# A change to a kernel

A Trainium2 kernel in raw Bass. Each change is traced through the code before it is run; then its result is given, and at the end why.

## The inputs

From the reference program:

~~~python
kernel_name = 'mk_sandwich_d1_jaxref_r4_cb061b'
_drawn_inputs = setup_inputs
def setup_inputs(seed: int=0):
    np.random.seed(seed)
    _w = jnp.asarray
    def _L0_attn_setup():
        import jax, jax.numpy as jnp
        import numpy as np
        import math
        DIM = 256
        HEADS = 16
        HEAD_DIM = DIM // HEADS
        B, N = (1, 1024)
        key = jax.random.key(seed)
        k1, k2, k3, k4 = jax.random.split(key, 4)
        content = jax.random.normal(k1, (B, N, DIM), dtype=jnp.float32)
        Wq = jnp.eye(DIM, dtype=jnp.float32) + 0.02 * jax.random.normal(k2, (DIM, DIM), dtype=jnp.float32)
        Wk = jnp.eye(DIM, dtype=jnp.float32) + 0.02 * jax.random.normal(k3, (DIM, DIM), dtype=jnp.float32)
        Wv = jnp.eye(DIM, dtype=jnp.float32) + 0.02 * jax.random.normal(k4, (DIM, DIM), dtype=jnp.float32)
        return {'content': content, 'Wq': Wq, 'Wk': Wk, 'Wv': Wv}
    _L0_attn_in = _L0_attn_setup()
    def _L0_ffn_setup():
        import jax, jax.numpy as jnp
        import numpy as np
        B, S, D = (4, 512, 256)
        E, K = (8, 2)
        DFF = 4 * D
        key = jax.random.key(seed)
        k1, k2, k3, k4 = jax.random.split(key, 4)
        x = jax.random.normal(k1, (B, S, D), dtype=jnp.float32)
        router_w = jax.random.normal(k2, (D, E), dtype=jnp.float32) * (1.0 / np.sqrt(D))
        w_fc = jax.random.normal(k3, (E, D, DFF), dtype=jnp.float32) * (1.0 / np.sqrt(D))
        w_proj = jax.random.normal(k4, (E, DFF, D), dtype=jnp.float32) * (1.0 / np.sqrt(DFF))
        return {'x': x, 'router_w': router_w, 'w_fc': w_fc, 'w_proj': w_proj}
    _L0_ffn_in = _L0_ffn_setup()
    _d = {'L0_attn_content': _L0_attn_in['content'], 'L0_attn_Wq': _L0_attn_in['Wq'], 'L0_attn_Wk': _L0_attn_in['Wk'], 'L0_attn_Wv': _L0_attn_in['Wv'], 'L0_ffn_router_w': _L0_ffn_in['router_w'], 'L0_ffn_w_fc': _L0_ffn_in['w_fc'], 'L0_ffn_w_proj': _L0_ffn_in['w_proj']}
    _x0 = _d['L0_attn_content']
    _d['L0_attn_content'] = jax.random.normal(jax.random.fold_in(jax.random.key(seed), 1), (4, 1024, 256), dtype=_x0.dtype)
    del _x0
    return _d
def setup_inputs(seed=0):
    import zlib
    import numpy as np
    out = dict(_drawn_inputs(seed))
    spreads = {}
    factors = {}
    for name, (base, spread) in spreads.items():
        noise = np.random.default_rng([zlib.crc32(name.encode()), seed]).standard_normal(out[name].shape)
        drawn = base * np.exp(spread * noise) if base else spread * noise
        out[name] = jnp.asarray(drawn.astype(out[name].dtype))
    for name, factor in factors.items():
        out[name] = (out[name] * factor).astype(out[name].dtype)
    return out
~~~

## The kernel

This version passes the check below. Parts that the changes do not touch are left out, as marked.

~~~python
import concourse.bass as bass
from concourse import mybir
from contextlib import ExitStack
def sandwich(nc, x_d, wq_d, wk_d, wv_d, router_d, wfc_d, wproj_d, out_d):
    F32, BF16, I32, U32 = mybir.dt.float32, mybir.dt.bfloat16, mybir.dt.int32, mybir.dt.uint32
    ACT = mybir.ActivationFunctionType
    ALU = mybir.AluOpType
    AX = mybir.AxisListType
    ds = bass.ds
    P = 128
    NB, N, D = x_d.shape
    H, DH = 16, D // 16
    KC = D // P
    QT = N // P
    NH = NB * H
    TT = NB * QT
    E, _, FF = wfc_d.shape
    FC = FF // P
    TOPK = 2
    NT = TT * TOPK + E - 1
    REG = NB * N + P
    CT = 512
    TPC = CT // P
    CPB = N // CT
    TERMS = 6
    SROWS = TERMS * DH
    Q_SCALE = DH ** -0.5
    EPS = 1e-5
    WSTEP = KC * FF
    assert WSTEP == FC * D and CPB == 2 and N == 1024
    qk_d = nc.dram_tensor("qk_parts", [2, 3, NB * D, N], BF16, kind="Internal").ap()
# ... lines 32 to 36 left out
    with ctx:
        def sb(name, shape, dt=F32):
            return ctx.enter_context(nc.sbuf_tensor(name, shape, dt))
        def sem(name):
            return ctx.enter_context(nc.semaphore(name))
        wfc = sb("wfc", [P, E * WSTEP])
        arena = sb("arena", [P, E * WSTEP])
# ... lines 44 to 62 stand in the diff
            pa, pb = yx_f, x1_f
        else:
            pa = sb("pa", [P, 32 * KB])[:, :]
            pb = sb("pb", [P, 16 * KB])[:, :]
# ... lines 67 to 73 left out
        o = 12 * KB
        resid = [pb[:, o + s * CT:o + (s + 1) * CT] for s in range(2)]
        ident = sb("ident", [P, P])
        stats = sb("stats", [P, 2, TPC, 6])
        mv = sb("mv", [P, 2, TPC, 2])
# ... lines 79 to 86 stand in the diff
        mres = sb("mres", [P, 2, QT])
        zero8 = sb("zero8", [P, QT])
# ... lines 89 to 93 left out
        causal = sb("causal", [P, P])
# ... lines 95 to 97 left out
        po_sb = rt[:, 0:N]
# ... lines 99 to 127 left out
        first, valid, rowf = [rt[0:1, i * NT:(i + 1) * NT] for i in range(3)]
# ... lines 129 to 152 left out
        def bk(i):
            return ps[:, i, :]
        s_w = sem("s_w")
        s_ident = sem("s_ident")
        s_const = sem("s_const")
# ... lines 158 to 169 left out
        s_p3 = sem("s_p3")
        s_st = [sem(f"s_st{g}") for g in range(4)]
# ... lines 172 to 182 stand in the diff
        s_ex = sem("s_ex")
        s_vc = sem("s_vc")
        s_ST = sem("s_ST")
        s_expB = sem("s_expB")
        s_mask = sem("s_mask")
        s_pv = sem("s_pv")
# ... lines 189 to 196 stand in the diff
        s_pad = sem("s_pad")
        s_xin = sem("s_xin")
# ... lines 199 to 237 left out
        s_std3 = sem("s_std3")
        s_o = sem("s_o")
# ... lines 240 to 303 stand in the diff
            if NB > 2:
                with eng.Fori(1, NB - 1) as b:
                    for cc in range(CPB):
                        step(b, cc, True)
            if NB > 1:
                for cc in range(CPB):
                    step(NB - 1, cc, cc + 1 < CPB)
        @block.sync
        def _(sp):
            for s in range(CPB):
                sp.dma_start(xc[s], x_t[:, s * TPC:(s + 1) * TPC, :]).then_inc(s_x[s], 16)
            for w, src in enumerate((wq_d, wk_d, wv_d)):
                sp.dma_start(wqkv[:, w], src.rearrange("(k p) d -> p k d", p=P)).then_inc(s_w, 16)
            sp.dma_start(router[:, :, :], router_d.rearrange("(k p) e -> p k e", p=P)).then_inc(s_w, 16)
            def store_parts(b, cc):
                c = CPB * b + cc
                for g in range(4):
                    sp.wait_ge(s_p3, 4 * c + g + 1)
                    ty, cg = divmod(g, KC)
                    sp.dma_start(qk_d[ty, :, ds(b * D + cg * P, P), cc * CT:(cc + 1) * CT]
                                 .rearrange("s r t -> r s t"), parts[g]).then_inc(s_st[g], 16)
            def load_next(b, cc):
                sp.wait_ge(s_xt, KC * (CPB * b + cc + 1))
                sp.dma_start(xc[cc], x_t[:, ds((CPB * (b + 1) + cc) * TPC, TPC), :]).then_inc(s_x[cc], 16)
            if NB > 1:
                with sp.Fori(0, NB - 1) as b:
                    for cc in range(CPB):
# ... lines 331 to 370 stand in the diff
                             wproj_d[e].rearrange("(c p) d -> p c d", p=P)).then_inc(s_wp, 16)
            sp.wait_ge(s_pad, 1)
            sp.wait_ge(s_zero, 2)
            with sp.Fori(0, E) as e:
                at = sp.value_load(pad[0:1, ds(e, 1)], min_val=0, max_val=E * REG - P)
                sp.dma_start(xs_d[ds(at, P), :], zero).then_inc(s_xsz, 16)
            def fetch(t, s):
                at = sp.value_load(row[0:1, ds(t, 1)], min_val=0, max_val=E * REG - P)
                sp.dma_start(xslot[s], xs_d[ds(at, P), :]).then_inc(s_xs[s], 16)
            sp.wait_ge(s_tab, 1)
            sp.wait_ge(s_xsz, 16 * E)
            sp.wait_ge(s_sc, 16 * TT * TOPK)
            for s in range(2):
                fetch(s, s)
            def store_tile(t, s):
                sp.wait_ge(s_yo, t + 1)
                sp.dma_start(ys_d[ds(t * P, P), :], yslot[s]).then_inc(s_ys[s], 16)
# ... lines 388 to 400 left out
            with sp.Fori(0, TT // NG) as g:
                for j in range(NG):
                    sp.wait_ge(s_o, NG * g + j + 1)
                    sp.dma_start(out_t[:, ds(NG * g + j, 1), :], ct[j][:, 1:2, :]).then_inc(s_out[j], 16)
            for j in range(NG):
                sp.wait_ge(s_out[j], 16 * TT // NG)
        @block.gpsimd
        def _(pool):
            pool.memset(ident[:, :], 0.0).then_inc(s_const, 1)
            pool.memset(lower[:, :], 1.0).then_inc(s_const, 1)
            pool.memset(tle[:, :, :], 1.0).then_inc(s_const, 1)
            pool.memset(ones[:, :], 1.0).then_inc(s_const, 1)
            pool.memset(causal[:, :], 1.0).then_inc(s_const, 1)
# ... lines 414 to 423 stand in the diff
            pool.iota(region[:, :], [[REG, E]], base=0, channel_multiplier=0,
                      allow_small_or_imprecise_dtypes=True).then_inc(s_const, 1)
            pool.iota(thr[:, :], [[P, TT]], base=0, channel_multiplier=0,
# ... lines 427 to 433 stand in the diff
                               base=0, pattern=[[1, P]], channel_multiplier=-1).then_inc(s_const, 1)
            pool.affine_select(out=causal[:, :], in_=causal[:, :], compare_op=ALU.is_ge, fill=0.0, base=0,
                               pattern=[[1, P]], channel_multiplier=-1).then_inc(s_const, 1)
            pool.affine_select(out=identb[:, :], in_=identb[:, :], compare_op=ALU.not_equal, fill=1.0,
# ... lines 438 to 444 stand in the diff
            pool.affine_select(out=tle[:, :, :], in_=tle[:, :, :], compare_op=ALU.is_ge, fill=0.0,
                               base=0, pattern=[[1, E], [-1, E]], channel_multiplier=0).then_inc(s_const, 1)
            def split(b, cc):
                for g in range(4):
                    n = 4 * (CPB * b + cc) + g
                    pool.wait_ge(s_p2, n + 1)
                    pool.tensor_tensor(parts[g][:, 2, :], resid[g % 2], parts[g][:, 1, :],
                                       ALU.subtract).then_inc(s_p3, 1)
# ... lines 453 to 464 stand in the diff
                        pool.tensor_tensor(parts_[:, 0, :], nm, zero8[:, :], ALU.add).then_inc(s_sp, 1)
                        pool.wait_ge(s_sp, 4 * h + 1)
                        pool.tensor_tensor(mres[:, s, :], nm, parts_[:, 0, :], ALU.subtract).then_inc(s_sp, 1)
                        pool.wait_ge(s_sp, 4 * h + 2)
                        pool.tensor_tensor(parts_[:, 1, :], mres[:, s, :], zero8[:, :], ALU.add).then_inc(s_sp, 1)
# ... lines 470 to 495 stand in the diff
            pool.memset(zero, 0.0).then_inc(s_zero, 1)
            def add_x1(g):
                pool.wait_ge(s_y2, g + 1)
                pool.tensor_tensor(x1[:, g * TPC:(g + 1) * TPC, :], x1[:, g * TPC:(g + 1) * TPC, :],
                                   yx[:, g * TPC:(g + 1) * TPC, :], ALU.add).then_inc(s_add, 1)
# ... lines 501 to 526 left out
        def _(act):
# ... lines 528 to 536 left out
            def project(b, cc, nxt):
                c = CPB * b + cc
                for g in range(4):
# ... lines 540 to 542 left out
                    wait_pos(act, s_st[g], 16 * c)
                    nc.scalar.mul(parts[g][:, 0, :], bk(2 + g), Q_SCALE if g < KC else 1.0).then_inc(s_p1, 1)
                if nxt:
                    copy_xn(c + 1, 1 - cc)
                for j in range(2):
                    act.wait_ge(s_v, 2 * c + j + 1)
                    for t in range(2):
                        i = TPC * cc + 2 * j + t
                        dst = v_sb.rearrange("p (b h i d) -> p b h i d", b=NB, h=H, i=QT)[:, ds(b, 1), :, i, :]
                        ins = nc.scalar.copy(dst, bk(6 + j)[:, t * D:(t + 1) * D]
                                             .rearrange("p (b h d) -> p b h d", b=1, h=H))
                    ins.then_inc(s_ve, 1)
            root_c(0, 0)
            copy_xn(0, 0)
# ... lines 557 to 588 stand in the diff
            def root_y(g):
                act.wait_ge(s_vary, g + 1)
# ... lines 591 to 594 left out
            def copy_x2(g):
                for kc in range(KC):
                    act.wait_ge(s_x2t, KC * g + kc + 1)
                    nc.scalar.copy(x2T[:, kc, :], bk(kc)).then_inc(s_x2e, 1)
# ... lines 599 to 633 left out
        def _(pe):
# ... lines 635 to 644 left out
            def project(b, cc, nxt):
# ... lines 646 to 648 left out
                for g in range(4):
                    wait_pos(pe, s_res, 4 * c + g - 3)
                    ty, cg = divmod(g, KC)
# ... lines 652 to 657 left out
                for j in range(2):
                    wait_pos(pe, s_ve, 2 * c + j - 1)
                    for t in range(2):
                        for kc in range(KC):
                            ins = nc.tensor.matmul(bk(6 + j)[:, t * D:(t + 1) * D],
                                                   xnT[cc][:, kc, (2 * j + t) * P:(2 * j + t + 1) * P],
                                                   wqkv[:, 2, kc, :], start=(kc == 0), stop=(kc == KC - 1))
                    ins.then_inc(s_v, 1)
            turn(0, 0)
# ... lines 667 to 736 stand in the diff
                pe.wait_ge(s_x2, g + 1)
                for kc in range(KC):
                    wait_pos(pe, s_x2e, KC * g + kc - 1)
                    for t in range(TPC):
                        ins = nc.tensor.transpose(bk(kc)[:, t * P:(t + 1) * P],
                                                  yx[:, g * TPC + t, kc * P:(kc + 1) * P], ident[:, :])
                    ins.then_inc(s_x2t, 1)
                pe.wait_ge(s_x2e, KC * (g + 1))
# ... lines 745 to 751 left out
            def count(g):
# ... lines 753 to 756 left out
                for t in range(g * TPC, (g + 1) * TPC):
                    ins = nc.tensor.matmul(rank[:, t + 1:TT + 1, :], ones[:, :],
                                           oh_bf[:, t, :].unsqueeze(1).to_broadcast([P, TT - t, E]),
                                           start=False, stop=(t == TT - 1), skip_group_check=True)
# ... lines 761 to 763 left out
            for g in range(1, G):
                count(g - 1)
# ... lines 766 to 772 stand in the diff
                for kc in range(KC):
                    ins = nc.tensor.transpose(bk(0)[:, kc * P:(kc + 1) * P], xslot[s][:, kc * P:(kc + 1) * P],
                                              ident[:, :])
                ins.then_inc(s_mt, 1)
            def first_product(t, off):
                pe.wait_ge(s_me, t + 1)
                for hf in range(2):
                    wait_pos(pe, s_ge, 2 * t + hf - 1)
# ... lines 781 to 785 left out
            def transpose_h(t):
                for hf in range(2):
                    pe.wait_ge(s_ge, 2 * t + hf + 1)
                    wait_pos(pe, (s_hea, s_hed)[hf], t)
# ... lines 790 to 826 left out
        def _(dve):
# ... lines 828 to 855 left out
            def project(b, cc, nxt):
                c = CPB * b + cc
                for g in range(4):
# ... lines 859 to 864 left out
                    nc.vector.scalar_tensor_tensor(out=resid[g % 2], in0=bk(2 + g),
                                                   scalar=Q_SCALE if g < KC else 1.0, in1=parts[g][:, 0, :],
                                                   op0=ALU.mult, op1=ALU.subtract).then_inc(s_res, 1)
                    dve.wait_ge(s_res, 4 * c + g + 1)
                    wait_pos(dve, s_st[g], 16 * c)
                    nc.vector.tensor_copy(parts[g][:, 1, :], resid[g % 2]).then_inc(s_p2, 1)
                if nxt:
                    copy_xn(c + 1, 1 - cc)
            stats_c(0, 0, 16)
            apply_c(0, 0)
            copy_xn(0, 0)
# ... lines 876 to 924 stand in the diff
            G = TT // TPC
            def rows(buf, g):
                return [buf[:, ds(g * TPC + t, 1), :] for t in range(TPC)]
            def stats_y(g):
                ln_stats(rows(yx, g), 0, TPC, s_bny, CH * g, s_vary)
            def apply_y(g):
                dve.wait_ge(s_stdy, g + 1)
                ln_apply(rows(yx, g), rows(yx, g), 0, TPC, s_bny, CH * (g + 1)).then_inc(s_y2, 1)
# ... lines 933 to 935 left out
            def apply_x(g):
                dve.wait_ge(s_stdx, g + 1)
                ln_apply(rows(yx, g), rows(x1, g), 1, TPC, s_bnx, CH * (g + 1)).then_inc(s_x2, 1)
# ... lines 939 to 980 left out
            def group(g, third, fourth):
# ... lines 982 to 984 left out
                apply_x(g - 1)
                if third:
# ... lines 987 to 993 stand in the diff
                group(g, g >= 2, False)
            if G > 3:
                with dve.Fori(3, G) as g:
# ... lines 997 to 1124 left out
def kernel(**inputs):
# ... lines 1126 to 1131 left out
    for name in _INS:
        a = _np.ascontiguousarray(inputs[name])
        arrays[f"in_{name}"] = a
        args.append(nc.dram_tensor(f"in_{name}", a.shape, _mybir.dt.from_np(a.dtype), kind="ExternalInput").ap())
    shape = inputs[_INS[0]].shape
    args.append(nc.dram_tensor("out_0", shape, _mybir.dt.float32, kind="ExternalOutput").ap())
# ... lines 1138 to 1140 left out
~~~

## The check

Each version is built for the chip and then run in the instruction-level simulator with its race detector on. The run must end, and the outputs must be finite and agree with the reference within bounds. A version can fail by a data race, a semaphore race, a deadlock, NaN or inf, wrong values, a read of memory that it has not written, or a refusal by the build. The simulator fills memory that was never written with NaN and refuses most reads of bytes that still belong to an earlier tile.

## Change 1, to the kernel above

~~~diff
--- before.py
+++ after.py
@@ -44,19 +44,24 @@
         yx = sb("yx", [P, TT, D])
         x1 = sb("x1", [P, TT, D])
         KB = 256
+        GH = 4
+        NSL = 3
+        VW = DH + 1
+        GQK = GH * 2 * KB
         v_sb = arena[:, 0:NH * QT * DH]
         a0 = NH * QT * DH
-        qs = [arena[:, a0 + s * 2 * KB:a0 + (s + 1) * 2 * KB].bitcast(BF16) for s in range(4)]
-        a0 += 8 * KB
-        ks = [arena[:, a0 + s * 2 * KB:a0 + (s + 1) * 2 * KB].bitcast(BF16) for s in range(4)]
-        a0 += 8 * KB
-        NET = 6
-        et_sb = [arena[:, a0 + s * 512:a0 + (s + 1) * 512] for s in range(NET)]
-        a0 += NET * 512
-        VW = DH + 1
-        vh = [arena[:, a0 + s * QT * VW:a0 + (s + 1) * QT * VW].rearrange("p (i d) -> p i d", d=VW) for s in range(2)]
-        a0 += 2 * QT * VW
-        assert a0 <= E * WSTEP
+        slots = [arena[:, a0:a0 + 2 * GQK], arena[:, a0 + 2 * GQK:a0 + 4 * GQK], wfc[:, 6 * WSTEP:8 * WSTEP]]
+        assert a0 + 4 * GQK <= E * WSTEP and 2 * GQK == 2 * WSTEP
+        qs = [sl[:, 0:GQK].bitcast(BF16).rearrange("p (h n) -> p h n", h=GH) for sl in slots]
+        ks = [sl[:, GQK:2 * GQK].bitcast(BF16).rearrange("p (h n) -> p h n", h=GH) for sl in slots]
+        NET = 3
+        w0 = 2 * WSTEP
+        et_sb = [wfc[:, w0 + s * GH * 512:w0 + (s + 1) * GH * 512].rearrange("p (h q) -> p h q", h=GH)
+                 for s in range(NET)]
+        w0 += NET * GH * 512
+        vh = [wfc[:, w0 + s * GH * QT * VW:w0 + (s + 1) * GH * QT * VW].rearrange("p (h i d) -> p h i d", h=GH, d=VW)
+              for s in range(NSL)]
+        assert w0 + NSL * GH * QT * VW <= 6 * WSTEP
         yx_f = yx[:, :, :].rearrange("p t d -> p (t d)")
         x1_f = x1[:, :, :].rearrange("p t d -> p (t d)")
         if NB == 4:
@@ -79,8 +84,7 @@
         std = sb("std", [P, 2, TPC])
         rstd = sb("rstd", [P, 2, TPC])
         negmax = sb("negmax", [P, 2, QT])
-        den = sb("den", [P, 4, QT])
-        den_u = sb("den_u", [P, 4, QT])
+        den = sb("den", [P, NSL, GH, QT])
         den_t = sb("den_t", [P, QT, 4])
         rden = sb("rden", [P, QT, 4])
         mparts = sb("mparts", [P, 2, 3, QT], BF16)
@@ -172,11 +176,10 @@
         s_v = sem("s_v")
         s_ve = sem("s_ve")
         s_wfc = sem("s_wfc")
-        s_ld = [sem(f"s_ld{i}") for i in range(4)]
+        s_ld = [sem(f"s_ld{i}") for i in range(NSL)]
         s_S = sem("s_S")
         s_max = sem("s_max")
         s_exp = sem("s_exp")
-        s_denc = sem("s_denc")
         s_sp = sem("s_sp")
         s_mtp = sem("s_mtp")
         s_mtc = sem("s_mtc")
@@ -189,8 +192,8 @@
         s_poz = sem("s_poz")
         s_poc = sem("s_poc")
         s_T4 = sem("s_T4")
-        s_oc = sem("s_oc")
-        s_nc = sem("s_nc")
+        s_dt = sem("s_dt")
+        s_rc = sem("s_rc")
         s_norm = sem("s_norm")
         s_zero = sem("s_zero")
         s_xsz = sem("s_xsz")
@@ -240,64 +243,81 @@
         s_out = [sem(f"s_out{i}") for i in range(NG)]
         s_warm = sem("s_warm")
         block = ctx.enter_context(nc.Block())
-        U = 4 * QT
-        NGR = NH // 4
-        LAG_M, LAG_E, LAG_B, LAG_P = 9, 10, 12, 14
-        STEP_C, STEP_T, STEP_N, TAIL = (10, 13), (12, 16), (12, 16), 19
-        STEP_D = 2 * QT + 2
+        U = GH * QT
+        NGR = NH // GH
         MROW = 96
         MR = 3 * QT
-        assert SROWS == MROW and N == 1024
-        chunks = []
-        for i in range(QT):
-            for q0, q1 in ((i * P, 512), (max(i * P, 512), N)):
-                if q0 < q1:
-                    chunks.append((i, q0, q1 - q0, len(chunks)))
-        NC = len(chunks)
-        of_tile = {i: [ch for ch in chunks if ch[0] == i] for i in range(QT)}
-        assert NC % NET == 0
+        assert SROWS == MROW and N == 1024 and NGR == 16 and QT == 8
+        S_ORDER = (0, 7, 6, 1, 2, 5, 4, 3)
+        BURSTS = ((0, 0), (0, 1), (7, 1), (1, 0), (1, 1), (6, 1), (2, 0), (2, 1), (5, 1), (3, 0), (3, 1), (4, 1))
+        NBU = len(BURSTS)
+        NCH = NBU * GH
+        LAG_M, LAG_E, LAG_B, LAG_P = 9, 10, 4, 2
+        def extent(b):
+            i, hf = BURSTS[b]
+            q0 = max(i * P, hf * 512)
+            return q0, (hf + 1) * 512 - q0
+        def diagonal(b):
+            i, hf = BURSTS[b]
+            return hf == i // 4
+        NDG = sum(diagonal(b) for b in range(NBU))
+        weight = [130 + extent(b)[1] for b in range(NBU) for _ in range(GH)]
+        at_chunk = [U + LAG_B + U * sum(weight[:c]) // sum(weight) for c in range(NCH)]
+        at_mask = [at_chunk[GH * b + GH - 1] for b in range(NBU)]
+        at_burst = [x + LAG_P for x in at_mask]
+        ends = [max(b for b in range(NBU) if BURSTS[b][1] == hf) for hf in range(2)]
+        at_poc = [at_burst[b] + 1 for b in ends]
+        at_turn = [x + 2 for x in at_poc]
+        at_m = [QT * hl + LAG_M for hl in range(GH)]
+        at_parts = [QT * hl + QT for hl in range(GH)]
+        at_ex = [QT * hl + LAG_E for hl in range(GH)]
+        AT_VH = U - 2
+        def due(at, k):
+            return [(n, x // U) for n, x in enumerate(at) if x % U == k]
         events = []
         for k in range(U):
-            if k in STEP_T:
-                events.append(("t", k, -4, STEP_T.index(k)))
-            if (k - LAG_M) % QT == 0:
-                events.append(("m", k, (k - LAG_M) // QT, 0))
-            for ch in of_tile[(k - LAG_B) % QT]:
-                events.append(("s", k, (k - LAG_B) // QT, ch[3]))
+            events += [("t", b, back) for b, back in due(at_turn, k)]
+            events += [("m", hl, back) for hl, back in due(at_m, k)]
+            events += [("s", c, back) for c, back in due(at_chunk, k)]
         assert len(events) % 2 == 0
-        at_event = {ev: n for n, ev in enumerate(events)}
-        def ebank(kind, k, hl, c):
-            return 4 + at_event[(kind, k, hl, c)] % 2
-        def free_bank(pe, p, first, tail, ev):
-            n = at_event[ev] - 2
+        at_event = {ev[:2]: n for n, ev in enumerate(events)}
+        def ebank(kind, n):
+            return 4 + at_event[(kind, n)] % 2
+        def live(p, back):
+            return not isinstance(p, int) or 0 <= p - back < NGR
+        def free_bank(pe, p, kind, n):
+            m, pp = at_event[(kind, n)] - 2, p
             while True:
-                back, m = (1, n + len(events)) if n < 0 else (0, n)
-                kind, _, hl, c = events[m]
-                if first and back:
-                    return
-                if not back and not live(hl, first, tail):
-                    n -= 2
+                if m < 0:
+                    m, pp = m + len(events), pp - 1
+                    if isinstance(pp, int) and pp < 0:
+                        return
+                what, c, back = events[m]
+                if not live(pp, back):
+                    m -= 2
                     continue
-                h = 4 * p + hl - 4 * back
-                if kind == "m":
-                    pe.wait_ge(s_mtc, h + 1)
-                elif kind == "s":
-                    pe.wait_ge(s_expB, NC * h + c + 1)
+                g = pp - back
+                if what == "m":
+                    pe.wait_ge(s_mtc, GH * g + c + 1)
+                elif what == "s":
+                    pe.wait_ge(s_expB, NCH * g + c + 1)
                 else:
-                    pe.wait_ge(s_oc, 2 * (p - back - 1) + c + 1)
+                    pe.wait_ge(s_norm, 2 * g + c + 1)
                 return
         CRT, CRP = 5, 3
-        def live(u, first, tail):
-            return not (first and u < 0) and not (tail and u >= 0)
+        NCONST = 24
         def wait_pos(eng, s, v):
             if isinstance(v, int) and v <= 0:
                 return
             eng.wait_ge(s, v)
         def groups(eng, body):
-            body(0, range(U), True, False)
-            with eng.Fori(1, NGR) as p:
-                body(p, range(U), False, False)
-            body(NGR, range(TAIL), False, True)
+            for p in range(NSL):
+                body(p, p)
+            with eng.Fori(0, (NGR - 1 - NSL) // NSL) as r:
+                for u in range(NSL):
+                    body(NSL * r + (NSL + u), u)
+            for p in range(NGR - 1, NGR + 2):
+                body(p, p % NSL)
         def chunk_steps(eng, step):
             for cc in range(CPB):
                 step(0, cc, NB > 1 or cc + 1 < CPB)
@@ -331,40 +351,40 @@
                         load_next(b, cc)
                         store_parts(b, cc)
             Q_TERMS, K_TERMS = (0, 1, 2, 0, 1, 0), (0, 0, 0, 1, 1, 2)
-            def load_head(h, s):
-                for ty, (dst, terms) in enumerate(((qs[s], Q_TERMS), (ks[s], K_TERMS))):
+            def load_group(g, u):
+                for ty, (dst, terms) in enumerate(((qs[u], Q_TERMS), (ks[u], K_TERMS))):
                     for r, part in enumerate(terms):
-                        sp.dma_start(dst[r * DH:(r + 1) * DH, :], qk_d[ty, part, ds(h * DH, DH), :])\
-                          .then_inc(s_ld[s], 16)
-            def first_heads():
-                sp.wait_ge(s_const, 18)
-                for g in range(4):
-                    sp.wait_ge(s_st[g], 16 * CPB)
-                for hl in range(4):
-                    load_head(hl, hl)
+                        sp.dma_start(dst[r * DH:(r + 1) * DH, :, :],
+                                     qk_d[ty, part, ds(g * (GH * DH), GH * DH), :].rearrange("(h d) n -> d h n", d=DH))\
+                          .then_inc(s_ld[u], 16)
             for cc in range(CPB):
                 store_parts(NB - 1, cc)
-                if cc == (CPB - 1 if NB == 1 else 0):
-                    first_heads()
+                if cc == 0:
+                    sp.wait_ge(s_const, NCONST - 6)
+                    for g in range(4):
+                        sp.wait_ge(s_st[g], 16 * CPB)
+                    load_group(0, 0)
+            for u in range(1, NSL):
+                load_group(u, u)
             for g in range(4):
                 sp.wait_ge(s_st[g], 16 * NB * CPB)
             sp.wait_ge(s_ve, 2 * NB * CPB)
             sp.dma_start(x1[:, :, :], x_t).then_inc(s_xin, 16)
             wfc_v = wfc_d.rearrange("e (k p) f -> p (e k) f", p=P)
             wfc_s = wfc[:, :].rearrange("p (c f) -> p c f", f=FF)
-            PIECES = 2 * E * KC
-            HF = FF // 2
-            def load_wfc(j):
-                at = (slice(None), ds(j // 2, 1), ds((j % 2) * HF, HF))
-                sp.dma_start(wfc_s[at], wfc_v[at]).then_inc(s_wfc, 16)
-            for j in [0, 1] + list(range(2 * NGR, PIECES)):
-                load_wfc(j)
-            with sp.Fori(1, NGR) as p:
-                for hl in range(4):
-                    sp.wait_ge(s_ST, NC * (4 * p + hl - 3))
-                    load_head(4 * p + hl, hl)
-                    if hl % 2:
-                        load_wfc(2 * p + hl // 2)
+            def load_wfc(c):
+                sp.dma_start(wfc_s[:, c:c + 1, :], wfc_v[:, c:c + 1, :]).then_inc(s_wfc, 16)
+            for c in range(2 * KC):
+                load_wfc(c)
+            with sp.Fori(0, (NGR - 1 - NSL) // NSL) as r:
+                for u in range(NSL):
+                    sp.wait_ge(s_ST, NCH * (NSL * r + (u + 1)))
+                    load_group(NSL * r + (NSL + u), u)
+            sp.wait_ge(s_ST, NCH * (NGR - NSL))
+            load_group(NGR - 1, (NGR - 1) % NSL)
+            sp.wait_ge(s_pv, NBU * NGR)
+            for c in range(2 * KC, E * KC):
+                load_wfc(c)
             sp.wait_ge(s_pv, NH * QT)
             for e in range(E):
                 sp.dma_start(arena[:, e * WSTEP:(e + 1) * WSTEP].rearrange("p (c d) -> p c d", c=FC),
@@ -414,10 +434,12 @@
             pool.memset(identb[:, :], 0.0).then_inc(s_const, 1)
             pool.memset(dmask[:, :], 0.0).then_inc(s_const, 1)
             pool.memset(zero8[:, :], 0.0).then_inc(s_const, 1)
-            for s in range(2):
-                pool.memset(vh[s], 1.0).then_inc(s_const, 1)
-            for s in range(4):
-                pool.memset(ks[s], 1.0).then_inc(s_const, 1)
+            for u in range(NSL):
+                pool.memset(vh[u], 1.0).then_inc(s_const, 1)
+            pool.wait_ge(s_const, 8 + NSL)
+            for u in range(NSL):
+                pool.memset(ks[u][MROW:MROW + MR], 1.0).then_inc(s_const, 1)
+            pool.wait_ge(s_const, 8 + 2 * NSL)
             pool.memset(cst0[:, :], 0.0).then_inc(s_zero, 1)
             pool.iota(iota_e[:, :], [[1, E]], base=0, channel_multiplier=0,
                       allow_small_or_imprecise_dtypes=True).then_inc(s_const, 1)
@@ -427,7 +449,7 @@
                       allow_small_or_imprecise_dtypes=True).then_inc(s_const, 1)
             pool.iota(iota_t[:, :], [[1, NT]], base=0, channel_multiplier=0,
                       allow_small_or_imprecise_dtypes=True).then_inc(s_const, 1)
-            pool.wait_ge(s_const, 18)
+            pool.wait_ge(s_const, NCONST - 6)
             pool.affine_select(out=ident[:, :], in_=ident[:, :], compare_op=ALU.not_equal, fill=1.0,
                                base=0, pattern=[[-1, P]], channel_multiplier=1).then_inc(s_ident, 1)
             pool.affine_select(out=lower[:, :], in_=lower[:, :], compare_op=ALU.is_gt, fill=0.0,
@@ -438,7 +460,7 @@
                                base=0, pattern=[[-1, P]], channel_multiplier=1).then_inc(s_const, 1)
             for part in range(3):
                 if part:
-                    pool.wait_ge(s_const, 21 + part)
+                    pool.wait_ge(s_const, NCONST - 3 + part)
                 pool.affine_select(out=dmask[:, :], in_=dmask[:, :], compare_op=ALU.not_equal, fill=1.0,
                                    base=-MROW - QT * part, pattern=[[-1, QT]],
                                    channel_multiplier=1).then_inc(s_const, 1)
@@ -453,12 +475,13 @@
             with pool.Fori(0, NB) as b:
                 for cc in range(CPB):
                     split(b, cc)
-            pool.wait_ge(s_const, 24)
-            def body(p, ks_, first, tail):
-                for k in ks_:
-                    if k % QT == 0 and live(k - QT, first, tail):
-                        hl = k // QT - 1
-                        h, s = 4 * p + hl, hl % 2
+            pool.wait_ge(s_const, NCONST)
+            def body(p, u):
+                for k in range(U):
+                    for hl, back in due(at_parts, k):
+                        if not live(p, back):
+                            continue
+                        h, s = GH * (p - back) + hl, hl % 2
                         nm, parts_ = negmax[:, s, :], mparts[:, s]
                         pool.wait_ge(s_max, QT * h + QT)
                         wait_pos(pool, s_mtp, h - 1)
@@ -470,26 +493,32 @@
                         pool.wait_ge(s_sp, 4 * h + 3)
                         pool.tensor_tensor(parts_[:, 2, :], mres[:, s, :], parts_[:, 1, :],
                                            ALU.subtract).then_inc(s_sp, 1)
-                    if (k - LAG_E) % QT == 0 and live(k - LAG_E, first, tail):
-                        hl = (k - LAG_E) // QT
-                        h = 4 * p + hl
-                        wait_pos(pool, s_pv, QT * (h - 1))
-                        wait_pos(pool, s_mask, U * p + k - LAG_B)
+                    for hl, back in due(at_ex, k):
+                        if not live(p, back):
+                            continue
+                        h = GH * (p - back) + hl
                         pool.wait_ge(s_mtc, h + 1)
-                        pool.tensor_tensor(qs[hl % 4][MROW:MROW + MR, :].rearrange("p (i q) -> p i q", i=QT),
+                        pool.tensor_tensor(qs[(u - back) % NSL][MROW:MROW + MR, hl, :]
+                                           .rearrange("p (i q) -> p i q", i=QT),
                                            mT[MROW:MROW + MR, :].unsqueeze(1).to_broadcast([MR, QT, P]),
                                            dmask[MROW:MROW + MR, :].unsqueeze(2).to_broadcast([MR, QT, P]),
                                            ALU.mult).then_inc(s_ex, 1)
                         pool.wait_ge(s_ex, h + 1)
-                        pool.tensor_copy(vh[hl % 2][:, :, 0:DH], v_sb[:, ds(h * QT * DH, QT * DH)]
+                    if k == AT_VH and live(p, 0):
+                        wait_pos(pool, s_pv, NBU * (p - 2))
+                        pool.tensor_copy(vh[u][:, :, :, 0:DH].rearrange("p h i d -> p (h i) d"),
+                                         v_sb[:, ds(p * (GH * QT * DH), GH * QT * DH)]
                                          .rearrange("p (i d) -> p i d", d=DH)).then_inc(s_vc, 1)
-                    if live(k - LAG_B, first, tail):
-                        hl, i = divmod(k - LAG_B, QT)
-                        h = 4 * p + hl
-                        _, _, _, n = of_tile[i][0]
-                        pool.wait_ge(s_expB, NC * h + n + 1)
-                        blk = et_sb[n % NET][:, 0:P]
-                        pool.tensor_tensor(blk, blk, causal[:, :], ALU.mult).then_inc(s_mask, 1)
+                        pool.wait_ge(s_vc, p + 1)
+                    for b, back in due(at_mask, k):
+                        if not live(p, back) or not diagonal(b):
+                            continue
+                        g = p - back
+                        pool.wait_ge(s_expB, NCH * g + GH * (b + 1))
+                        blk = et_sb[b % NET][:, :, 0:P]
+                        pool.tensor_tensor(blk, blk, causal[:, :].unsqueeze(1).to_broadcast([P, GH, P]),
+                                           ALU.mult).then_inc(s_mask, 1)
+                        pool.wait_ge(s_mask, NDG * g + sum(diagonal(x) for x in range(b + 1)))
             groups(pool, body)
             pool.wait_ge(s_xin, 16)
             pool.wait_ge(s_norm, 2 * NGR)
@@ -557,32 +586,33 @@
             chunk_steps(act, project)
             act.wait_ge(s_warm, 1)
             nc.scalar.activation(warm[:, 1:2], cst0[:, 0:1], ACT.Exp).then_inc(s_warm, 1)
-            def body(p, ks_, first, tail):
-                for k in ks_:
-                    if (k - LAG_M) % QT == 0 and live(k - LAG_M, first, tail):
-                        hl = (k - LAG_M) // QT
-                        h = 4 * p + hl
+            def body(p, u):
+                for k in range(U):
+                    for hl, back in due(at_m, k):
+                        if not live(p, back):
+                            continue
+                        h = GH * (p - back) + hl
                         act.wait_ge(s_mtp, h + 1)
                         wait_pos(act, s_ex, h)
                         nc.scalar.copy(mT[MROW:MROW + MR, :],
-                                       bk(ebank("m", k, hl, 0))[MROW:MROW + MR, 0:P]).then_inc(s_mtc, 1)
-                    if live(k - LAG_B, first, tail):
-                        hl, i = divmod(k - LAG_B, QT)
-                        h = 4 * p + hl
-                        for (_, q0, nq, n) in of_tile[i]:
-                            act.wait_ge(s_ST, NC * h + n + 1)
-                            hb, nb = divmod(n - NET, NC)
-                            wait_pos(act, s_pv, QT * (h + hb) + chunks[nb][0] + 1)
-                            nc.scalar.activation(et_sb[n % NET][:, 0:nq], bk(ebank("s", k, hl, n))[:, 0:nq],
-                                                 ACT.Exp).then_inc(s_expB, 1)
-                    if not tail:
-                        hl, i = divmod(k, QT)
+                                       bk(ebank("m", hl))[MROW:MROW + MR, 0:P]).then_inc(s_mtc, 1)
+                    for c, back in due(at_chunk, k):
+                        if not live(p, back):
+                            continue
+                        g, (b, hl) = p - back, divmod(c, GH)
+                        nq = extent(b)[1]
+                        act.wait_ge(s_ST, NCH * g + c + 1)
+                        wait_pos(act, s_pv, NBU * g + b - NET + 1)
+                        nc.scalar.activation(et_sb[b % NET][:, hl, 0:nq], bk(ebank("s", c))[:, 0:nq],
+                                             ACT.Exp).then_inc(s_expB, 1)
+                    if live(p, 0):
+                        hl, i = k // QT, S_ORDER[k % QT]
                         act.wait_ge(s_max, U * p + k + 1)
-                        if i == 0:
-                            wait_pos(act, s_denc, 4 * p + hl - 3)
+                        if k == 0:
+                            wait_pos(act, s_dt, 2 * (p - 2))
                         sc = ps[:, 2 * (k % 2):2 * (k % 2) + 2, :].rearrange("p b q -> p (b q)")[:, i * P:N]
                         nc.scalar.activation(sc, sc, ACT.Exp, bias=negmax[:, hl % 2, i:i + 1],
-                                             accum_out=den[:, hl, i:i + 1]).then_inc(s_exp, 1)
+                                             accum_out=den[:, u, hl, i:i + 1]).then_inc(s_exp, 1)
             groups(act, body)
             act.wait_ge(s_warm, 2)
             nc.scalar.activation(warm[:, 0:1], cst0[:, 0:1], ACT.Sqrt).then_inc(s_warm, 1)
@@ -667,70 +697,75 @@
             chunk_steps(pe, project)
             pe.wait_ge(s_res, 4 * NB * CPB)
             pe.wait_ge(s_ve, 2 * NB * CPB)
-            def body(p, ks_, first, tail):
-                for k in ks_:
-                    if k in STEP_T and not first:
-                        b = STEP_T.index(k)
-                        ev = ("t", k, -4, b)
-                        free_bank(pe, p, first, tail, ev)
-                        pe.wait_ge(s_poc, 2 * p - 1 + b)
+            def body(p, u):
+                for k in range(U):
+                    for b, back in due(at_turn, k):
+                        if not live(p, back):
+                            continue
+                        free_bank(pe, p, "t", b)
+                        pe.wait_ge(s_poc, 2 * (p - back) + b + 1)
                         for t in range(4):
-                            ins = nc.tensor.transpose(bk(ebank(*ev))[:, t * P:(t + 1) * P],
+                            ins = nc.tensor.transpose(bk(ebank("t", b))[:, t * P:(t + 1) * P],
                                                       po_sb[:, (4 * b + t) * P:(4 * b + t + 1) * P], ident[:, :])
                         ins.then_inc(s_T4, 1)
-                    if not tail:
-                        hl, i = divmod(k, QT)
-                        if i == 0:
-                            pe.wait_ge(s_ld[hl], 16 * 2 * TERMS * (p + 1))
+                    if live(p, 0):
+                        hl, i = k // QT, S_ORDER[k % QT]
+                        if k == 0:
+                            pe.wait_ge(s_ld[u], 16 * 2 * TERMS * ((p - u) // NSL + 1) if isinstance(p, int) else
+                                       (16 * 2 * TERMS // NSL) * (p + (NSL - u)))
                         wait_pos(pe, s_exp, U * p + k - 1)
                         for hf in range(2):
-                            ins = nc.tensor.matmul(bk(2 * (k % 2) + hf), qs[hl][0:SROWS, i * P:(i + 1) * P],
-                                                   ks[hl][0:SROWS, hf * 512:(hf + 1) * 512], start=True, stop=True)
+                            ins = nc.tensor.matmul(bk(2 * (k % 2) + hf), qs[u][0:SROWS, hl, i * P:(i + 1) * P],
+                                                   ks[u][0:SROWS, hl, hf * 512:(hf + 1) * 512], start=True, stop=True)
                         ins.then_inc(s_S, 1)
-                    if (k - LAG_M) % QT == 0 and live(k - LAG_M, first, tail):
-                        hl = (k - LAG_M) // QT
-                        h = 4 * p + hl
-                        free_bank(pe, p, first, tail, ("m", k, hl, 0))
+                    for hl, back in due(at_m, k):
+                        if not live(p, back):
+                            continue
+                        h = GH * (p - back) + hl
+                        free_bank(pe, p, "m", hl)
                         pe.wait_ge(s_sp, 4 * h + 4)
-                        nc.tensor.matmul(bk(ebank("m", k, hl, 0))[MROW:MROW + MR, 0:P],
+                        nc.tensor.matmul(bk(ebank("m", hl))[MROW:MROW + MR, 0:P],
                                          mparts[:, hl % 2].rearrange("p s i -> p (s i)"), identb[:, :],
                                          start=True, stop=True).then_inc(s_mtp, 1)
-                    if live(k - LAG_B, first, tail):
-                        hl, i = divmod(k - LAG_B, QT)
-                        h = 4 * p + hl
+                    for c, back in due(at_chunk, k):
+                        if not live(p, back):
+                            continue
+                        g, (b, hl) = p - back, divmod(c, GH)
+                        v, i, (q0, nq) = (u - back) % NSL, BURSTS[b][0], extent(b)
+                        if b == 0:
+                            pe.wait_ge(s_ex, GH * g + hl + 1)
+                        free_bank(pe, p, "s", c)
+                        nc.tensor.matmul(bk(ebank("s", c))[:, 0:nq],
+                                         ks[v][0:MROW + MR, hl, i * P:(i + 1) * P],
+                                         qs[v][0:MROW + MR, hl, q0:q0 + nq],
+                                         start=True, stop=True).then_inc(s_ST, 1)
+                    for b, back in due(at_burst, k):
+                        if not live(p, back):
+                            continue
+                        g, v, (i, hf), (q0, nq) = p - back, (u - back) % NSL, BURSTS[b], extent(b)
+                        et, q, diag = et_sb[b % NET], q0 % 512, P if diagonal(b) else 0
+                        if b == 0:
+                            pe.wait_ge(s_vc, g + 1)
                         if i == 0:
-                            pe.wait_ge(s_ex, h + 1)
-                        for (_, q0, nq, n) in of_tile[i]:
-                            free_bank(pe, p, first, tail, ("s", k, hl, n))
-                            nc.tensor.matmul(bk(ebank("s", k, hl, n))[:, 0:nq],
-                                             ks[hl % 4][0:MROW + MR, i * P:(i + 1) * P],
-                                             qs[hl % 4][0:MROW + MR, q0:q0 + nq],
-                                             start=True, stop=True).then_inc(s_ST, 1)
-                    if live(k - LAG_P, first, tail):
-                        hl, i = divmod(k - LAG_P, QT)
-                        h, j = 4 * p + hl, 32 * (hl % 4)
-                        if i == 0:
-                            pe.wait_ge(s_vc, h + 1)
-                        for (_, q0, nq, n) in of_tile[i]:
-                            pe.wait_ge(s_expB, NC * h + n + 1)
-                            out, et = bk(6 + q0 // 512), et_sb[n % NET]
-                            if i == 0 and hl == 0:
-                                wait_pos(pe, s_poc, 2 * p - 1 + q0 // 512)
-                            q = q0 % 512
-                            diag = P if q0 == i * P else 0
-                            if nq > diag:
-                                ins = nc.tensor.matmul(out[j:j + VW, q + diag:q + nq], vh[hl % 2][:, i, :],
-                                                       et[:, diag:nq], start=(i == 0), stop=False,
+                            wait_pos(pe, s_poc, 2 * (g - 1) + hf + 1)
+                        pe.wait_ge(s_expB, NCH * g + GH * (b + 1))
+                        if nq > diag:
+                            for hl in range(GH):
+                                j = 32 * hl
+                                ins = nc.tensor.matmul(bk(6 + hf)[j:j + VW, q + diag:q + nq], vh[v][:, hl, i, :],
+                                                       et[:, hl, diag:nq], start=(i == 0), stop=False,
                                                        skip_group_check=True)
-                            if diag:
-                                pe.wait_ge(s_mask, QT * h + i + 1)
-                                ins = nc.tensor.matmul(out[j:j + DH, q:q + P], vh[hl % 2][:, i, 0:DH], et[:, 0:P],
-                                                       start=False, stop=False, skip_group_check=True)
+                        if diag:
+                            pe.wait_ge(s_mask, NDG * g + sum(diagonal(x) for x in range(b + 1)))
+                            for hl in range(GH):
+                                j = 32 * hl
+                                ins = nc.tensor.matmul(bk(6 + hf)[j:j + DH, q:q + P], vh[v][:, hl, i, 0:DH],
+                                                       et[:, hl, 0:P], start=False, stop=False, skip_group_check=True)
                         ins.then_inc(s_pv, 1)
             pe.wait_ge(s_poz, 1)
-            pe.wait_ge(s_const, 24)
+            pe.wait_ge(s_const, NCONST)
             groups(pe, body)
-            pe.wait_ge(s_expB, NC * NH)
+            pe.wait_ge(s_expB, NCH * NGR)
             pe.wait_ge(s_exp, QT * NH)
             pe.wait_ge(s_norm, 2 * NGR)
             def route(g):
@@ -766,7 +801,7 @@
                 route(g)
             count(G - 1)
             pe.wait_ge(s_tab, 1)
-            pe.wait_ge(s_wfc, 16 * 2 * E * KC)
+            pe.wait_ge(s_wfc, 16 * E * KC)
             def transpose_x(t, s):
                 pe.wait_ge(s_xs[s], 16 * (t // 2 + 1) if isinstance(t, int) else t * 8 + 8 * (2 - s))
                 wait_pos(pe, s_me, t)
@@ -876,49 +911,40 @@
             chunk_steps(dve, project)
             dve.wait_ge(s_ve, 2 * NB * CPB)
             nc.vector.memset(ps[:, 6:8, :], 0.0).then_inc(s_poz, 1)
-            def body(p, ks_, first, tail):
-                for k in ks_:
-                    if k in STEP_T and not first:
-                        b = STEP_T.index(k)
-                        dve.wait_ge(s_T4, 2 * p - 1 + b)
-                        nc.vector.tensor_copy(po_sb[:, b * 512:(b + 1) * 512],
-                                              bk(ebank("t", k, -4, b))).then_inc(s_oc, 1)
-                    if not tail:
-                        hl, i = divmod(k, QT)
+            def body(p, u):
+                for k in range(U):
+                    if live(p, 0):
+                        hl, i = k // QT, S_ORDER[k % QT]
                         dve.wait_ge(s_S, U * p + k + 1)
-                        if i == 0:
-                            wait_pos(dve, s_sp, 4 * (4 * p + hl - 1))
+                        if k % QT == 0:
+                            wait_pos(dve, s_sp, 4 * (GH * p + hl - 1))
                         nc.vector.tensor_reduce(negmax[:, hl % 2, i:i + 1], ps[:, 2 * (k % 2):2 * (k % 2) + 2, :],
                                                 AX.XY, ALU.max, negate=True).then_inc(s_max, 1)
-                    for b in range(2):
-                        o4 = po_sb[:, b * 512:(b + 1) * 512].rearrange("p (i h r) -> p i h r", i=4, h=4)
+                    for b, back in due(at_poc, k):
+                        if not live(p, back):
+                            continue
+                        g = p - back
+                        dve.wait_ge(s_pv, NBU * g + ends[b] + 1)
+                        wait_pos(dve, s_T4, 2 * (g - 1) + b + 1)
+                        nc.vector.tensor_copy(po_sb[:, b * 512:(b + 1) * 512], bk(6 + b)).then_inc(s_poc, 1)
+                    for b, back in due(at_turn, k):
+                        if not live(p, back):
+                            continue
+                        g, v = p - back, (u - back) % NSL
+                        o4 = bk(ebank("t", b)).rearrange("p (i h r) -> p i h r", i=4, h=GH)
                         sl = slice(4 * b, 4 * b + 4)
-                        if first or not STEP_N[b] <= k <= STEP_N[b] + 2:
-                            continue
-                        if k == STEP_N[b]:
-                            dve.wait_ge(s_denc, 4 * p)
-                            dve.wait_ge(s_oc, 2 * p - 1 + b)
-                            nc.vector.tensor_tensor(den_t[:, sl, :], o4[:, :, :, DH],
-                                                    den_u[:, :, sl].rearrange("p h i -> p i h"),
-                                                    ALU.add).then_inc(s_nc, 1)
-                        elif k == STEP_N[b] + 1:
-                            dve.wait_ge(s_nc, 4 * p - 3 + 2 * b)
-                            nc.vector.reciprocal(rden[:, sl, :], den_t[:, sl, :]).then_inc(s_nc, 1)
-                        else:
-                            dve.wait_ge(s_nc, 4 * p - 2 + 2 * b)
-                            hh, bb = (4 * (p - 1)) % H, (4 * (p - 1)) // H
-                            dst = yx[:, ds(bb * QT + 4 * b, 4), ds(hh * DH, 4 * DH)]
-                            nc.vector.tensor_tensor(dst.rearrange("p i (h d) -> p i h d", h=4), o4[:, :, :, 0:DH],
-                                                    rden[:, sl, :].unsqueeze(3).to_broadcast([P, 4, 4, DH]),
-                                                    ALU.mult).then_inc(s_norm, 1)
-                    if k in STEP_C and not first:
-                        b = STEP_C.index(k)
-                        dve.wait_ge(s_pv, U * p - 4 * (1 - b))
-                        nc.vector.tensor_copy(po_sb[:, b * 512:(b + 1) * 512], bk(6 + b)).then_inc(s_poc, 1)
-                    if (k - STEP_D) % QT == 0 and live(k - STEP_D, first, tail):
-                        hl = (k - STEP_D) // QT
-                        dve.wait_ge(s_exp, QT * (4 * p + hl + 1))
-                        nc.vector.tensor_copy(den_u[:, hl % 4, :], den[:, hl % 4, :]).then_inc(s_denc, 1)
+                        dve.wait_ge(s_T4, 2 * g + b + 1)
+                        dve.wait_ge(s_exp, U * (g + 1))
+                        nc.vector.tensor_tensor(den_t[:, sl, :], o4[:, :, :, DH],
+                                                den[:, v, :, sl].rearrange("p h i -> p i h"), ALU.add).then_inc(s_dt, 1)
+                        dve.wait_ge(s_dt, 2 * g + b + 1)
+                        nc.vector.reciprocal(rden[:, sl, :], den_t[:, sl, :]).then_inc(s_rc, 1)
+                        dve.wait_ge(s_rc, 2 * g + b + 1)
+                        hh, bb = (GH * g) % H, (GH * g) // H
+                        dst = yx[:, ds(bb * QT + 4 * b, 4), ds(hh * DH, GH * DH)]
+                        nc.vector.tensor_tensor(dst.rearrange("p i (h d) -> p i h d", h=GH), o4[:, :, :, 0:DH],
+                                                rden[:, sl, :].unsqueeze(3).to_broadcast([P, 4, GH, DH]),
+                                                ALU.mult).then_inc(s_norm, 1)
             groups(dve, body)
             dve.wait_ge(s_norm, 2 * NGR)
             dve.wait_ge(s_xin, 16)
@@ -987,7 +1013,7 @@
                     choose(g - 2)
                 if fourth:
                     place(g - 3)
-            dve.wait_ge(s_const, 24)
+            dve.wait_ge(s_const, NCONST)
             stats_y(0)
             apply_y(0)
             for g in range(1, min(G, 3)):
~~~

### Trace

1. Hunks in diff order.
   - Buffers: `qs`, `ks`, `et_sb`, `vh` move to group slots in `arena` and `wfc`. NSL=3, NET=3.
   - `den` gains a slot index and `den_u` goes.
   - Semaphores: `s_ld` shrinks to 3, `s_denc`/`s_oc`/`s_nc` go, `s_dt`/`s_rc` arrive.
   - Schedule: `BURSTS`, `at_*` tables, a new `free_bank` over banks 4 and 5, a new `groups`.
   - Sync: `load_group`, new `s_wfc` pieces, a new wait on `s_pv`.
   - Pool: memsets, `s_const` counts, new body with batched mask and `vh` copy.
   - Act: batched exp chunks into `et_sb`.
   - PE: S, transposed S, PV bursts and turns; banks 0-7; `s_pv` once per burst; later `s_wfc` count.
   - DVE: max, PSUM copy to `po_sb`, normalisation straight from banks 4/5; later `NCONST`.

2. Space and shapes. With NB=4, H=16, QT=8, NH=64; FF=1024, KC=2, WSTEP=2048. `a0 = 64*8*16 = 8192` and GQK = 2048, so `a0 + 4*GQK = 16384 = E*WSTEP`, which meets the assert. In `wfc`, `w0` starts at 4096; three et slots take 6144, reaching 10240; three vh slots take 3*4*8*17 = 1632, reaching 11872, below 12288. Slot 2 is `wfc[12288:16384]`. GQK fp32 words become 4096 bf16, which is 4 heads by 1024. All four regions are disjoint, and the early `load_wfc(0..3)` covers 0:4096 only.

3. Counts on `s_const`. The eight first memsets, 3 for `vh`, 3 for `ks` and 4 iotas make 18 = `NCONST - 6`. The intermediate waits `8 + NSL` = 11 and `8 + 2 * NSL` = 14 match their positions. Later affine_selects wait at 22 and 23, as `NCONST - 3 + part` gives. No blockage here.

4. Does `groups` visit each group once? Static p=0,1,2; Fori 0..(12//3=4) with three bodies gives 3..14; then 15,16,17, with 16 and 17 only draining. Chunk positions start at 36 and end near 67, so bursts end near 69, copies near 70 and turns near 72. The largest `back` is 2, and p=17 with back 2 is group 15. All work of all 16 groups is emitted.

5. Load gating. `load_group` issues 12 DMAs at 16, or 192 per group. PE waits `192*((p-u)//3+1)` for static p; the dynamic form `64*(p+(3-u))` gives 384 at p=3,u=0. The reload of slot 0 with group 3 waits `s_ST >= 48`, all transposed scores of group 0. Group 15 waits 48*13 = 624, so group 12, the last user of slot 0, is finished. Each wait asks for every increment issued so far, so no partial DMA count satisfies it.

6. Are `ks` rows 96:120 and `qs` rows 96:120 written before the 120-row matmul? The rows of `ks` come from `pool.memset(ks[u][MROW:MROW + MR], 1.0)`, ordered before the loads by `sp.wait_ge(s_const, NCONST - 6)`. The `qs` rows come from the pool multiply, and PE waits `s_ex` at `GH * g + hl + 1`. Rows 0:96 come from the DMA. Nothing unwritten is read.

7. Reuse of the et slots. Act waits `s_pv >= NBU * g + b - NET + 1`; for g=0,b=3 that is 1, so burst 0 has been consumed. Pool masks columns 0:128 after `s_expB >= 48*g + 4*(b+1)`. PE reads columns from `diag` without the mask and 0:128 after `s_mask`. The `vh` slot waits `s_pv >= 12*(p-2)`, so group p-3, its previous user, is done. These hold.

8. PSUM. Events number 2+4+48 = 54, even, so bank parity persists across groups. `free_bank` takes the event two back and waits on `s_mtc`, `s_expB` or `s_norm`, its last reader. PV starts on banks 6 and 7 at i=0, with `wait_pos(pe, s_poc, 2 * (g - 1) + hf + 1)` for the copy of the former group. At burst 0 the start matmul covers columns 128:512; the Trainium skill's PSUM page says such a matmul clears the bits of the whole bank in the quadrants it writes, so the diagonal matmul without start overwrites columns 0:128. Row DH of those columns keeps the zero from `s_poz`. The sum is right.

9. Normalisation. `den` slot v is read after `s_exp >= 32*(g+1)`, and Act re-uses the slot after `s_dt >= 2*(p-2)`. `s_dt`, `s_rc` and `s_norm` each rise by 1 per half, giving the totals 2*NGR expected later. Ordered.

10. `s_pv` is a semaphore whose unit changed. Before, PE did `then_inc(s_pv, 1)` once per (head, tile), for 64*8 = 512. Now `ins.then_inc(s_pv, 1)` stands at the end of the burst loop, once for all four heads: 12 bursts per group, 16 groups, 192 in all. Which waits were converted?
   - Act, Pool and DVE use `NBU * ...`: converted.
   - Sync's new `sp.wait_ge(s_pv, NBU * NGR)` asks 192: reached.
   - Directly after `load_wfc` for c = 4..15, the context line `sp.wait_ge(s_pv, NH * QT)` is still there and asks 512.

11. Can anything lift `s_pv` from 192 to 512? The only printed increment is the burst one in PE's body. The printed names show no other producer. So the sync queue halts at 512 after loading `wfc`, before the `wproj` loads into `arena`.

12. Consequence. After that line sync would load `wproj` (`s_wp`), zero `xs_d` regions (`s_xsz`) and `fetch` tiles (`s_xs`). PE gets past `s_wfc >= 16*E*KC = 256` (4 + 12 = 16 pieces), then `transpose_x` waits `s_xs[0] >= 16`, which is never posted. Sync can never issue the output stores either. The halt happens on every schedule.

13. Weighing. The attention pipeline traced to its end without an unordered access or unwritten read, so nothing printed fails before the stall. The one fault is the stale wait of 512 against a final count of 192. The forecast is a hang.

Verdict before the run: it deadlocks (chance of passing: 2 in 100).

### Result

The version deadlocked.

~~~text
DeadlockException: Deadlock detected!
simulate(): machine quiescent with 13 timeline(s) still parked — deadlock:
  The program has branches, so an instruction said to be still to come may never run.
  Core 0: SP is stuck at I-405 (DMACopy, kernel.py:390): s_pv (Sem138) is 192 and must be >= 512. Everything found on this core that adds to it has run; PE I-7682 (Matmult, kernel.py:762) is the last in program order.
  Core 0: PL is stuck at I-1828 (EventSemaphore, just before kernel.py:552): s_ys0 (Sem184) is 0 and must be >= 576. SP I-525 (DMACopy, kernel.py:407) would add 16, but comes 46 instructions after I-405, where SP is stuck; 2 more instructions would add to it.
  Core 0: DVE is stuck at I-10688 (TensorCopy, kernel.py:1081): s_mt (Sem175) is 0 and must be >= 1. PE I-7909 (Matmult, kernel.py:809) would add 1, but comes 1 instruction after I-7908, where PE is stuck; 6 more inst
~~~

## Trying a fix

Steps 10 to 12 found this fault. SP's I-405 is held by `sp.wait_ge(s_pv, NH * QT)`, which asks 512, while `s_pv` ends at 192 = `NBU * NGR`. The PL and DVE waits on `s_ys0` and `s_mt` follow. The repair converts this wait to the new unit.

~~~diff
--- before.py
+++ after.py
@@ -386,5 +386,5 @@
             for c in range(2 * KC, E * KC):
                 load_wfc(c)
-            sp.wait_ge(s_pv, NH * QT)
+            sp.wait_ge(s_pv, NBU * NGR)
             for e in range(E):
                 sp.dma_start(arena[:, e * WSTEP:(e + 1) * WSTEP].rearrange("p (c d) -> p c d", c=FC),
~~~

The count of 192 is reached, so SP goes on to the `wproj` loads. It still covers the last reads of `arena`: PE's score matmuls precede the last burst in its queue, and PE waited on `s_vc` and `s_ex` for the Pool accesses. PE and DVE had already reached the expert phase when they parked. What remains is that phase, which never ran with the new layout; its code is unchanged, so a hidden second fault is unlikely. Chance of passing: 91 in 100.

The patched version passed the check.

The run confirms that the wait of 512 was the only fault the check meets: the loads, the expert phase and the output stores now finish within bounds. It was not run on a chip. The patch cures the fault and gives up no overlap. The replaced wait adds no order, since `sp.wait_ge(s_pv, NBU * NGR)` already stands before the last `load_wfc` loop in the same queue. No other printed `s_pv` wait needs mending.

## Why change 1 failed

The rule is that a wait for at least a count can pass only if the increments reach that count, and both sides come from the code's own loops. In the kernel before the change, PE raised `s_pv` once per head and tile, so the total equalled `NH * QT` and the wait held the `wproj` loads off `arena` until attention was done. A chip would hang too: the Trainium skill's page on debugging hangs lists unsatisfiable semaphore waits as a usual cause.

The trace in hindsight. Steps 10 and 11 decided it, and both hold. The load pieces recount: 4 + 12 = 16, so `s_wfc` reaches 256, and PE being parked one instruction before I-7909, which would raise `s_mt`, agrees with step 12. The patched version, which differs only in the count of that one wait, bears out in the simulator what steps 2 to 9 concluded about space, counts and ordering.

To carry over. When a change alters how often a semaphore is incremented, recount it and check that every wait on it still asks for a count that is reached and that stands for the work it must cover, unchanged context lines included.
